# A change to a kernel

A Trainium2 kernel in raw Bass. Each change is traced through the code before it is run; then its result is given, and at the end why.

## The inputs

From the reference program:

~~~python
kernel_name = 'mk_decoder_postln_d2_seqx_r8_8bd1a4'
~~~

The reference program's inputs, by name, type and shape:

~~~text
x: float32 [2, 512, 128]
ctx_1024: float32 [2, 77, 128]
L0_attn_w_attn: float32 [384, 128]
L0_attn_b_attn: float32 [384]
L0_attn_w_proj: float32 [128, 128]
L0_attn_b_proj: float32 [128]
L0_xattn_Wq: float32 [128, 128]
L0_xattn_Wk: float32 [128, 128]
L0_xattn_Wv: float32 [128, 128]
L0_xattn_Wo: float32 [128, 128]
L0_xattn_lambda_param: float32 []
L0_xattn_ln1_g: float32 [128]
L0_xattn_ln1_b: float32 [128]
L0_xattn_ln2_g: float32 [128]
L0_xattn_ln2_b: float32 [128]
L0_xattn_ffn_w1: float32 [128, 512]
L0_xattn_ffn_b1: float32 [512]
L0_xattn_ffn_w2: float32 [512, 128]
L0_xattn_ffn_b2: float32 [128]
L0_ffn_Wr: float32 [128, 8]
L0_ffn_br: float32 [8]
L0_ffn_W1: float32 [8, 128, 128]
L0_ffn_b1: float32 [8, 128]
L0_ffn_W2: float32 [8, 128, 128]
L0_ffn_b2: float32 [8, 128]
L1_attn_time_decay: float32 [128]
L1_attn_time_first: float32 [128]
L1_attn_time_mix_k: float32 [1, 1, 128]
L1_attn_time_mix_v: float32 [1, 1, 128]
L1_attn_time_mix_r: float32 [1, 1, 128]
L1_attn_Wk: float32 [128, 128]
L1_attn_Wv: float32 [128, 128]
L1_attn_Wr: float32 [128, 128]
L1_attn_Wo: float32 [128, 128]
L1_xattn_Wq: float32 [128, 128]
L1_xattn_bq: float32 [128]
L1_xattn_Wk: float32 [128, 128]
L1_xattn_bk: float32 [128]
L1_xattn_Wv: float32 [128, 128]
L1_xattn_bv: float32 [128]
L1_xattn_Wo: float32 [128, 128]
L1_xattn_bo: float32 [128]
L1_ffn_w1_w: float32 [512, 128]
L1_ffn_w1_s: float32 [512]
L1_ffn_w2_w: float32 [512, 128]
L1_ffn_w2_s: float32 [512]
L1_ffn_h1_w: float32 [512, 512]
L1_ffn_h1_s: float32 [512]
L1_ffn_h2_w: float32 [512, 512]
L1_ffn_h2_s: float32 [512]
L1_ffn_w3_w: float32 [128, 512]
L1_ffn_w3_s: float32 [128]
~~~

## The kernel

This version passes the check below. Parts that the changes do not touch are left out, as marked.

~~~python
from contextlib import ExitStack
import concourse.bass as bass
from concourse import mybir
F32 = mybir.dt.float32
BF16 = mybir.dt.bfloat16
U32 = mybir.dt.uint32
ALU = mybir.AluOpType
ACT = mybir.ActivationFunctionType
AX = mybir.AxisListType
P = 128
NB = 2
T = 512
TT = T // P
NKEY = 77
NE = 8
TOPK = 2
NF = 4
EPS = 1e-5
VW = 32
H0, D0 = 16, 8
HX = (8, 16)
# ... lines 22 to 24 left out
NS = len(QPART)
# ... lines 26 to 28 left out
G = 4
NG0 = H0 // G
FIRST = {"q": 1, "val": 1, "split": 3, "stack": 16 * NS, "msc": TT * HX[0] // G, "mx": TT * HX[0] // G, "mt": 1,
# ... lines 32 to 39 stand in the diff
EXP_UNITS = [[(h, 0, 0)] for h in range(G)] + [[(h, 3, 0), (h, 1, 128)] for h in range(G)] \
    + [[(0, 2, 0), (1, 2, 256)], [(2, 2, 0), (3, 2, 256)]]
NX = len(EXP_UNITS)
DIAGONALS = [(T, 1)] * G + [(P, 2)] * G + [(256, 2)] * 2
# ... lines 44 to 49 stand in the diff
        items += [(n + j / NM, "max", n, j) for j in range(NM)]
# ... lines 51 to 65 stand in the diff
    def cross(L):
        groups = HX[L] // G
        out = [((f"cross_query{L}",), 11.0)]
        out += [((f"cross_max{L}", i, g), 0.5) for i in range(TT) for g in range(groups)]
        out += [((f"cross_rowmax{L}",), 7.0)]
        for g in range(groups + 1):
            if g < groups:
                out += [((f"cross_score{L}", G * g + k), 0.6) for k in (0, 1)]
            if g:
                out.append(((f"cross_values{L}", g - 1), 0.8))
            if g < groups:
                out += [((f"cross_score{L}", G * g + k), 0.6) for k in (2, 3)]
            if g:
                out += [((f"cross_den{L}", g - 1), 0.4), ((f"cross_div{L}", g - 1), 0.4)]
        return out + [((f"cross_out{L}",), 4.0)]
# ... lines 81 to 95 stand in the diff
        def sb(name, shape, dt=F32):
            return ctx.enter_context(nc.sbuf_tensor(name, shape, dt))
        def sem(name):
            return ctx.enter_context(nc.semaphore(name))
        def sems(name):
            return [sem(f"{name}_{b}") for b in range(NB)]
        w = {}
        for name, (shape, _) in LOADS.items():
# ... lines 104 to 106 left out
        center, mean, ident = (w["const"][:, P * i:P * (i + 1)] for i in range(3))
# ... lines 108 to 110 left out
        col = {name: w["cols"][:, i:i + n] for name, i, n in COLS}
# ... lines 112 to 114 left out
        qe = pair("qe", [P, T])
# ... lines 116 to 119 left out
        kstack = pair("kstack", [P, H0, T], BF16)
        work = pair("work", [P, 1792])
# ... lines 122 to 124 left out
        v0 = sb("v0", [P, NB, TT, H0, VW])
        probs = sb("probs", [P, NPROB, T])
        mx = pair("mx", [P, TT * H0])
        mt = pair("mt", [64, 2, P])
        mp = pair("mp", [64, 3, P], BF16)
        wmix = [sb(f"wmix{i}", [P, 2, P]) for i in range(3)]
        omm = sb("omm", [P, 3])
# ... lines 132 to 138 left out
        wh = [v0[:, i, :, :, :].rearrange("p a h c -> p (a h c)").rearrange("p (k n) -> p k n", k=NF)
              for i in range(2)]
        qx = [kstack[b][:, 0:8, :] for b in range(NB)]
# ... lines 142 to 147 stand in the diff
            parts = area[:, 2 * n:2 * n + 3 * n // 2].bitcast(BF16).rearrange("p (i t) -> p i t", i=3)
            return area[:, 0:n], area[:, n:2 * n], parts
        q_split = [split_tiles(work[b], T) for b in range(NB)]
        k_split = [split_tiles(wide[b], T) for b in range(NB)]
        kx_split = [(z[L][:, 0:NB * NKEY], z[L][:, NB * NKEY:2 * NB * NKEY],
                     qe[L][:, 0:3 * NB * NKEY // 2].bitcast(BF16).rearrange("p (i t) -> p i t", i=3))
                    for L in range(2)]
        psum = ctx.enter_context(nc.psum_tensor("psum", [P, 8, 512], F32))
        def bank(i):
# ... lines 157 to 164 stand in the diff
        s_load = {name: sem("load_" + name) for name in LOAD_GROUPS}
        def loaded(engine, name):
            group = next(g for g, names in LOAD_GROUPS.items() if name in names)
            n = len(LOAD_GROUPS[group]) if group != "x" else NB
            engine.wait_ge(s_load[group], 16 * n)
# ... lines 170 to 178 left out
        s_kx_val = sem("kx_value")
# ... lines 180 to 183 left out
        s_wmix = sem("wmix")
        s_small = sem("small")
        s_param = sem("param")
# ... lines 187 to 193 left out
        s_exp = sem("exp_done")
        s_mask = sem("masked")
        s_pv = sem("values_done")
        s_den = sem("denominators")
        s_rec = sem("reciprocal")
        s_div = sem("divided")
        s_proj = sems("projected")
        s_wh = sem("load_wh")
        s_z, s_cent, s_sq, s_var, s_rstd, s_aff, s_x = (
            sems(n) for n in ("residual", "centered", "squared", "variance", "rstd", "gained", "state"))
# ... lines 204 to 212 left out
                              "expert_gelu", "expert_down"))
        s_rk, s_rcp, s_rscan, s_rpool, s_rexp, s_rout = (
            sems(n) for n in ("mix_proj", "mix_copied", "mix_dve", "mix_pool", "mix_exp", "mix_out"))
# ... lines 216 to 226 stand in the diff
            def load(name):
                group = next(g for g, names in LOAD_GROUPS.items() if name in names)
                sp.dma_start(w[name][:], dram[name]).then_inc(s_load[group], 16)
            for name in ("x", "qk", "cols", "const"):
                if name == "x":
                    for b in range(NB):
                        sp.dma_start(state(b), dram["x"][:, T * b:T * (b + 1)]).then_inc(s_load["x"], 16)
# ... lines 234 to 238 left out
            def stack(dst, parts, which, d, done, split, n, value, m):
                for part in range(3):
                    if part == 0:
                        sp.wait_ge(value, m)
                    else:
                        sp.wait_ge(split, n + part + 1)
                    for s in range(NS):
                        if which[s] == part:
                            sp.dma_start(dst[d * s:d * (s + 1)], parts[:, part, :]).then_inc(done, 16)
            for u in range(2 * NB):
                b, is_key = u // 2, u % 2
                if u % 2 == 0:
                    sp.wait_ge(s_vzero, b + 1)
                else:
                    sp.wait_ge(s_zero, 8 * b + 1)
                if is_key:
# ... lines 255 to 277 stand in the diff
                              x_split[b], L * FIRST["split"], x_val[b], L + 1)
                    if step == f"cross_rowmax{L}":
                        q = qx[b] if L == 0 else qstack[b]
                        for i in range(3):
                            if i == 0:
                                sp.wait_ge(x_mval[b], L + 1)
# ... lines 284 to 290 stand in the diff
            sp.wait_ge(s_store, 16 * NB)
        @block.tensor
        def _(pe):
            loaded(pe, "x")
# ... lines 295 to 300 left out
            for L in range(2):
                pe.matmul(psum[:, 6, 256 * L:256 * L + NB * NKEY], w["xkv"][:, 2 * P * L:2 * P * L + P],
                          w["ctx"][:, :], start=True, stop=True, skip_group_check=True).then_inc(s_kx, 1)
            for b in range(NB):
                pe.wait_ge(s_qk_val, b + 1)
                for k in range(TT):
                    o = psum[:, b, P * k:P * (k + 1)]
                    pe.matmul(o, state(b)[:, P * k:P * (k + 1)], w["v0"][:, 0:P], start=True, stop=False)
                    mm = pe.matmul(o, ones, w["v0"][0:1, P:2 * P], start=False, stop=True)
                mm.then_inc(s_v0, 1)
            pe.wait_ge(s_qk_val, 3)
            for L in range(2):
                for b in range(NB):
                    o = psum[0:NKEY, 2, P * (2 * L + b):P * (2 * L + b + 1)]
                    pe.matmul(o, w["ctx"][:, NKEY * b:NKEY * (b + 1)], w["xkv"][:, 2 * P * L + P:2 * P * (L + 1)],
                              start=True, stop=L == 0)
                    if L == 1:
# ... lines 318 to 335 stand in the diff
                        pe.wait_ge(s_stack[2 * b], 16 * NS)
                        pe.wait_ge(s_stack[2 * b + 1], 16 * NS)
                        pe.wait_ge(s_zero, 7 * b + 3)
                    o = turn(kind, n, j)
                    width = P * (i + 1)
                    for k in range(nh):
# ... lines 342 to 344 left out
                        mm = pe.matmul(o[:, width * (k + 1) - P:width * (k + 1)], ident_b[:, :], mask_b[:, :],
                                       start=False, stop=True, skip_group_check=True)
                    mm.then_inc(s_msc, 1)
                if kind == "rowmax":
                    o = turn(kind, n)
                    pe.wait_ge(s_mx, NM * (n + 1))
                    pe.transpose(o[0:G * TT, 0:P], mx[n % 2][:, 0:G * TT], ident).then_inc(s_mt, 1)
                if kind == "score":
# ... lines 353 to 367 stand in the diff
                if kind in VALUE_UNITS:
# ... lines 369 to 386 stand in the diff
                    o = turn(kind, n)
                    for k in range(NG0):
# ... lines 389 to 395 stand in the diff
                if step.startswith("norm_var"):
                    pe.wait_ge(s_sq[b], int(step[-1]) + 1)
                    pe.matmul(own(b, 1), mean, sq[b][:, :], start=True, stop=True).then_inc(s_var[b], 1)
                for L in range(2):
# ... lines 400 to 405 left out
                    if step == f"cross_max{L}":
                        i, g = at
                        u = i * (HX[L] // G) + g
                        if u == 0:
                            pe.wait_ge(x_stack[b], L * FIRST["stack"] + 16 * NS)
                            pe.wait_ge(s_kx_stack, 2 * 16 * NS)
                        if u >= 4:
                            pe.wait_ge(x_mx[b], L * FIRST["mx"] + u - 3)
                        for k in range(G):
                            h = G * g + k
                            mm = pe.matmul(own(b, u % 4)[:, NKEY * k:NKEY * (k + 1)], q[:, h, P * i:P * (i + 1)],
                                           kx[L][:, h, NKEY * b:NKEY * (b + 1)], start=True, stop=True)
                        mm.then_inc(x_msc[b], 1)
# ... lines 419 to 425 stand in the diff
                            pe.wait_ge(x_maug[b], L * FIRST["maug"] + 48)
                        if h >= 2:
                            pe.wait_ge(x_exp[b], L * FIRST["exp"] + h - 1)
                        pe.matmul(own(b, h % 2)[0:NKEY, :], kx[L][:, h, NKEY * b:NKEY * (b + 1)], q[:, h, :],
                                  start=True, stop=True).then_inc(x_sc[b], 1)
                    if step == f"cross_values{L}":
                        g, = at
                        pe.wait_ge(x_exp[b], L * FIRST["exp"] + G * (g + 1))
                        if g >= 2:
                            pe.wait_ge(x_div[b], L * FIRST["div"] + g - 1)
# ... lines 436 to 442 stand in the diff
                        ng = HX[L] // G
                        loaded(pe, "xo")
                        pe.wait_ge(x_div[b], L * FIRST["div"] + ng)
                        for k in range(ng):
                            c = P * (2 * L + k)
                            mm = pe.matmul(own(b, 0), w["xo"][:, c:c + P], w4[b][:, k, :],
                                           start=k == 0, stop=k == ng - 1)
                        mm.then_inc(x_out[b], 1)
# ... lines 451 to 456 left out
                if step == "ffn_down":
                    for j in range(NF):
                        pe.wait_ge(s_relu[b], max(j + 1, 1))
                        mm = pe.matmul(own(b, 0), w["ffn"][:, P * (NF + j):P * (NF + j + 1)], w4[b][:, j, :],
# ... lines 461 to 472 left out
                if step == "expert_down":
                    for k in range(TOPK):
                        pe.wait_ge(s_egelu[b], k + 1)
                        mm = pe.matmul(own(b, 2), work[b][:, MOE * k + P:MOE * k + 2 * P], w4[b][:, k, :],
                                       start=k == 0, stop=k == TOPK - 1)
                    mm.then_inc(s_edown[b], 1)
                if step == "mix_in":
                    pe.wait_ge(s_wmix, 6)
# ... lines 481 to 485 left out
                if step == "mix_out":
                    pe.wait_ge(s_rscan[b], MIX_DVE)
                    pe.matmul(own(b, 3), w["mix"][:, 3 * P:4 * P], scratch[b][:, 7, :],
                              start=True, stop=True).then_inc(s_rout[b], 1)
# ... lines 490 to 514 stand in the diff
                    for k in range(NF):
                        mm = pe.matmul(own(b, 0), w["gate"][:, P * (2 * NF + k):P * (2 * NF + k + 1)],
                                       w4[b][:, k, :], start=k == 0, stop=k == NF - 1)
                    mm.then_inc(s_dn[b], 1)
        @block.scalar
        def _(act):
            def value_and_first(src, dst, first, bias, scale=1.0):
                if bias is None:
                    act.activation(dst, src, ACT.Copy, scale=scale)
                    return act.activation(first, src, ACT.Copy, scale=scale)
                act.activation(dst, src, ACT.Identity, bias=bias)
                return act.activation(first, src, ACT.Identity, bias=bias)
            def reciprocal(tile, chain, done):
                act.activation(tile, tile, ACT.Ln).then_inc(chain, 1)
# ... lines 529 to 531 left out
            def tables(name):
                if held[0] != name:
                    act.preload_act_table_set(name)
                    held[0] = name
            tables(LN_EXP)
            loaded(act, "cols")
            act.activation(decay[:, 0:1], col["decay"], ACT.Exp).then_inc(s_small, 1)
            act.activation(keep[:, 0:1], col["lambda"], ACT.Exp, scale=-1.0).then_inc(s_small, 1)
            for u in range(2 * NB):
                act.wait_ge(s_qk, u + 1)
                value, _, parts = (q_split, k_split)[u % 2][u // 2]
                value_and_first(bank(u), value, parts[:, 0, :], col["bq" if u % 2 == 0 else "bk"]) \
                    .then_inc(s_qk_val, 1)
            for L in range(2):
                act.wait_ge(s_kx, 2)
# ... lines 547 to 559 stand in the diff
                    v = NX * n + j
# ... lines 561 to 572 stand in the diff
                if step.startswith(("norm_var", "mix_scan", "mix_divide", "cross_score", "cross_den")):
                    tables(LN_EXP)
                if step.startswith("norm_var"):
# ... lines 576 to 581 left out
                    act.activation(rstd[b][:, :], rstd[b][:, :], ACT.Exp, scale=-0.5).then_inc(s_rstd[b], 1)
                for L in range(2):
                    if step == f"cross_query{L}":
                        act.wait_ge(x_q[b], L * FIRST["q"] + 1)
                        value, _, parts = q_split[b]
                        value_and_first(own(b, 0), value, parts[:, 0, :], None if L == 0 else col["xbq"]) \
                            .then_inc(x_val[b], 1)
# ... lines 589 to 602 stand in the diff
                        act.wait_ge(x_den[b], L * FIRST["den"] + g + 1)
                        reciprocal(den_tile(b, g), x_rec[b], 2 * (L * FIRST["den"] + g))
                if step == "ffn_up":
                    for j in range(NF):
# ... lines 607 to 609 left out
                if step == "expert_up":
                    tables("gelu_and_others")
                    for k in range(TOPK):
                        act.wait_ge(s_eup[b], k + 1)
                        act.activation(w4[b][:, k, :], own(b, k), ACT.Gelu,
                                       bias=work[b][:, MOE * k + 2 * P:MOE * k + 2 * P + 1]).then_inc(s_egelu[b], 1)
# ... lines 616 to 624 left out
                if step == "mix_scan":
                    s = scratch[b]
                    act.wait_ge(s_rscan[b], 5)
                    act.activation(s[:, 2:4, :], s[:, 2:4, :], ACT.Exp).then_inc(s_rexp[b], 1)
                    act.wait_ge(s_rpool[b], 1)
                    act.wait_ge(s_rscan[b], 6)
                    act.activation(s[:, 4:6, :], s[:, 4:6, :], ACT.Exp).then_inc(s_rexp[b], 1)
                if step == "mix_divide":
                    s = scratch[b]
                    act.wait_ge(s_rscan[b], 11)
# ... lines 635 to 653 stand in the diff
                dve.tensor_tensor(rest, value, parts[:, 0, :], ALU.subtract).then_inc(chain, 1)
                dve.wait_ge(chain, done + 1)
                dve.tensor_copy(parts[:, 1, :], rest).then_inc(chain, 1)
                dve.wait_ge(chain, done + 2)
                dve.tensor_tensor(parts[:, 2, :], rest, parts[:, 1, :], ALU.subtract).then_inc(chain, 1)
# ... lines 659 to 670 left out
            for b in range(NB):
                dve.wait_ge(s_v0, b + 1)
                dve.tensor_copy(v0[:, b, :, :, 0:D0].rearrange("p k h d -> p (k h) d"),
                                bank(b).rearrange("p (k d) -> p k d", d=D0)).then_inc(s_v0_out, 1)
            dve.wait_ge(s_small, 2)
            dve.tensor_scalar(keep[:, 1:2], keep[:, 0:1], 1.0, None, ALU.add).then_inc(s_param, 1)
            dve.wait_ge(s_param, 1)
            dve.reciprocal(keep[:, 0:1], keep[:, 1:2]).then_inc(s_param, 1)
            dve.wait_ge(s_param, 2)
            dve.tensor_scalar(keep[:, 2:3], keep[:, 0:1], -1.0, 1.0, ALU.mult, ALU.add).then_inc(s_param, 1)
            dve.tensor_scalar(decay[:, 1:2], decay[:, 0:1], -1.0, None, ALU.mult).then_inc(s_param, 1)
# ... lines 682 to 689 stand in the diff
                        for L in range(2):
                            dve.wait_ge(s_kx_val, L + 1)
                            split_rest(*kx_split[L], s_kx_split, 3 * L)
                        dve.wait_ge(s_vx, 1)
                        dve.wait_ge(s_zero, 12)
                        for L in range(2):
                            for c in range(NB):
                                o = psum[0:NKEY, 2, P * (2 * L + c):P * (2 * L + c + 1)]
                                dve.tensor_copy(vx[L][:, c, :, 0:DX[L]], o.rearrange("p (h d) -> p h d", d=DX[L])) \
                                    .then_inc(s_vx_out, 1)
                    if n >= 2 and j == 0:
# ... lines 701 to 707 stand in the diff
                    dve.wait_ge(s_mval, n + 1)
                    split_rest(mt[n % 2][0:G * TT, 0, :], mt[n % 2][0:G * TT, 1, :], mp[n % 2][0:G * TT],
# ... lines 710 to 726 stand in the diff
                    if n in (1, 2):
                        dst = qe[b] if n == 1 else z[b]
                        dve.scalar_tensor_tensor(out=dst[:, :], in0=own(b, 0), scalar=col[f"ln{n}_g"],
# ... lines 730 to 739 left out
                    else:
                        dve.tensor_tensor(state(b), own(b, 0), rstd[b][:, :], ALU.mult).then_inc(s_x[b], 1)
                for L in range(2):
                    if step == f"cross_query{L}":
                        dve.wait_ge(x_val[b], L * FIRST["val"] + 1)
                        split_rest(*q_split[b], x_split[b], L * FIRST["split"])
                    if step == f"cross_max{L}":
                        i, g = at
# ... lines 748 to 759 stand in the diff
                        dve.stream_shuffle(den_tile(b, g), own(b, 2 + g % 2), [DX[L]] * VW).then_inc(x_den[b], 1)
                    if step == f"cross_div{L}":
                        g, = at
                        dve.wait_ge(x_rec[b], 2 * (L * FIRST["den"] + g + 1))
                        if L == 0:
                            dve.scalar_tensor_tensor(out=w4[b][:, g, :], in0=own(b, 2 + g % 2),
                                                     scalar=keep[:, 2:3], in1=den_tile(b, g),
                                                     op0=ALU.mult, op1=ALU.mult).then_inc(x_div[b], 1)
# ... lines 768 to 770 left out
                    if step == f"cross_out{L}":
                        dve.wait_ge(x_out[b], L * FIRST["out"] + 1)
# ... lines 773 to 814 left out
                if step == "mix_scan":
# ... lines 816 to 833 left out
                    dve.tensor_tensor(s[:, 0, :], s[:, 0, :], s[:, 6, :], ALU.mult).then_inc(s_rscan[b], 1)
                if step == "mix_divide":
# ... lines 836 to 838 left out
                    dve.tensor_tensor(s[:, 7, :], s[:, 0, :], s[:, 2, :], ALU.mult).then_inc(s_rscan[b], 1)
                if step == "mix_out":
# ... lines 841 to 852 stand in the diff
                                             op0=ALU.mult, op1=ALU.add).then_inc(s_z[b], 1)
        @block.gpsimd
        def _(pool):
            def fill(stack, first, end, value):
                return pool.memset(stack[first:end, :, :].rearrange("p h t -> p (h t)").bitcast(F32), value)
            fill(kstack[0], 32, 64, ONES).then_inc(s_zero, 1)
            pool.wait_ge(s_zero, 1)
            fill(kstack[0], 64, P, 0.0).then_inc(s_zero, 1)
# ... lines 861 to 865 left out
            pool.memset(v0[:, :, :, :, :].rearrange("p b k h c -> p (b k h c)"), 0.0).then_inc(s_zero, 1)
# ... lines 867 to 875 left out
            fill(kstack[1], 32, 64, ONES).then_inc(s_zero, 1)
            pool.wait_ge(s_zero, 9)
            fill(kstack[1], 64, P, 0.0).then_inc(s_zero, 1)
# ... lines 879 to 882 left out
            pool.wait_ge(s_zero, 11)
            for L in range(2):
# ... lines 885 to 891 stand in the diff
                    step, m = DIAGONALS[j]
# ... lines 893 to 906 stand in the diff
                        e = pool.value_load(choice[b][0:1, k:k + 1], min_val=0, max_val=NE - 1)
                        pool.tensor_copy(work[b][:, MOE * k:MOE * (k + 1)],
                                         w["moe"][:, bass.ds(e * MOE, MOE)]).then_inc(s_pick[b], 1)
# ... lines 910 to 916 left out
                    pool.tensor_scalar(qe[b][:, :], state(b), b2s[b][:, 1:2], None, ALU.add).then_inc(s_b2s[b], 1)
# ... lines 918 to 932 left out
MOE = 2 * P + 2
# ... lines 934 to 953 left out
def laid_out(i):
# ... lines 955 to 992 left out
    mix = np.stack([i[f"L1_attn_time_mix_{k}"].reshape(P) for k in "kvr"], 1)
# ... lines 994 to 1009 left out
def kernel(**inputs):
# ... lines 1011 to 1014 left out
    arrays, dram = {}, {}
    for name, a in laid_out(inputs).items():
        a = np.ascontiguousarray(a)
        arrays[f"in_{name}"] = a
        dram[name] = nc.dram_tensor(f"in_{name}", a.shape, mybir.dt.from_np(a.dtype), kind="ExternalInput").ap()
# ... lines 1020 to 1023 left out
~~~

## The check

Each version is built for the chip and then run in the instruction-level simulator with its race detector on. The run must end, and the outputs must be finite and agree with the reference within bounds. A version can fail by a data race, a semaphore race, a deadlock, NaN or inf, wrong values, a read of memory that it has not written, or a refusal by the build. The simulator fills memory that was never written with NaN and refuses most reads of bytes that still belong to an earlier tile. The race detector takes semaphore waits and drains, with what follows from them, as order. Queue order serves between TensorE's matmuls and transposes, except in the row-tile case below; on another engine it does not order a compute instruction's write after an earlier compute instruction's read, whatever the distance. It also counts as data races, when nothing orders them, two engines on one PSUM bank and 32-partition quadrant, reads included; two matmuls from different row tiles of one tiling mode into one bank and quadrant; and two Pool instructions in which different Q7 cores both read or both write the same 16 partitions, the cores being counted from each operand's start partition. A wait on an engine's compute instruction covers its earlier compute instructions. Most reads of SBUF or PSUM bytes last written under another tensor's name are refused, padding included.

## Change 1, to the kernel above

~~~diff
--- before.py
+++ after.py
@@ -32,8 +32,9 @@
          "mval": 1, "msplit": 3, "maug": 48, "sc": HX[0], "exp": HX[0], "pv": HX[0] // G,
          "den": HX[0] // G, "div": HX[0] // G, "out": 1}
 LN_EXP = "natural_log_exp_and_others"
-RING_BANKS = (4, 5)
-OFFSET = 0.3
+SCORE_BANKS = ((0, 1, 2, 6), (5, 6))
+RING_BANKS = ((4, 5), (4,))
+OUT_BANKS = ((3, 7), (7, 7))
 NEG = -1e38
 MAX_UNITS = [(0, 0, 4), (1, 0, 2), (1, 2, 2)] + [(i, h, 1) for i in (2, 3) for h in range(G)]
 NM = len(MAX_UNITS)
@@ -44,6 +45,8 @@
 VALUE_UNITS = {"values0": range(0, 4), "values1": range(4, 8), "values2": range(8, 10)}
 NPROB = 8
 LAG = 1.95
+PACE = (13.0, 17.0)
+CAUSAL = ("max", "rowmax", "score", "values0", "values1", "values2", "denominator", "divide", "project")
 def causal_items():
     items = []
     for n in range(NB * NG0):
@@ -51,15 +54,18 @@
         items.append((n + 1 + 1.5 / NM, "rowmax", n, 0))
         parts = [("score", n, 0), ("score", n, 1), ("values1", n - 1, 0), ("score", n, 2), ("score", n, 3),
                  ("values2", n - 1, 0), ("score", n, 4), ("denominator", n - 1, 0), ("score", n, 5),
-                 ("score", n, 6), ("values0", n, 0), ("score", n, 7), ("divide", n - 1, 0), ("score", n, 8),
+                 ("score", n, 6), ("divide", n - 1, 0), ("values0", n, 0), ("score", n, 7), ("score", n, 8),
                  ("score", n, 9)]
         items += [(n + LAG + k / len(parts), *part) for k, part in enumerate(parts) if part[1] >= 0]
     last = NB * NG0 - 1
     items += [(last + LAG + 1, "values1", last, 0), (last + LAG + 1.05, "values2", last, 0)]
     items += [(last + LAG + 1.1, "denominator", last, 0), (last + LAG + 1.12, "divide", last, 0)]
     for b in range(NB):
-        items.append((NG0 * (b + 1) + LAG + 0.95 + 0.3 * (b == 1), "project", b, 0))
-    return [i[1:] for i in sorted(items, key=lambda i: i[0])]
+        items.append((PROJECT[b], "project", b, 0))
+    return [(us(at), *i) for at, *i in sorted(items, key=lambda i: i[0])]
+PROJECT = (NG0 + LAG + 0.95, 2 * NG0 + LAG + 1.25)
+def us(groups):
+    return PACE[0] * min(groups, PROJECT[0]) + PACE[1] * max(0, groups - PROJECT[0])
 def later_steps():
     def norm(n):
         return [((f"norm_mean{n}",), 2.0), ((f"norm_var{n}",), 3.2)]
@@ -81,15 +87,20 @@
     chain = norm(0) + cross(0) + norm(1) + [(("ffn_up",), 3.5), (("ffn_down",), 4.5)] + norm(2) + norm(3)
     chain += [(("route",), 3.5), (("expert_up",), 3.0), (("expert_down",), 3.0)] + norm(4)
     chain += [(("mix_in",), 7.0), (("mix_scan",), 7.0), (("mix_divide",), 2.0), (("mix_out",), 2.0)] + norm(5)
-    chain += cross(1) + norm(6) + [(("gate",), 8.0), (("hidden1",), 15.0), (("hidden2",), 15.0), (("down",), 4.5)]
-    chain += norm(7)
+    chain += cross(1) + norm(6) + [((step, j), 1.8) for step in ("gate",) for j in range(NF)]
+    chain += [((step, j, k), 0.86) for step in ("hidden1", "hidden2") for j in range(NF) for k in range(NF)]
+    chain += [(("down",), 4.5)] + norm(7)
     timed = []
     for b in range(NB):
-        at = OFFSET * b
+        at = us(PROJECT[b]) + 1.5
         for (step, *args), takes in chain:
             timed.append((at, b, (step, b, *args)))
             at += takes
-    return [step for _, _, step in sorted(timed, key=lambda x: x[:2])]
+    return timed
+def order():
+    parts = [(at, 0, (kind, n, j, "", n // NG0 if kind != "project" else n, ())) for at, kind, n, j in causal_items()]
+    parts += [(at, 1, ("", 0, 0, step, b, tuple(args))) for at, b, (step, _, *args) in later_steps()]
+    return [part for _, _, part in sorted(parts, key=lambda p: p[:2])]
 def decoder(nc, dram, out):
     ctx = ExitStack()
     with ctx:
@@ -142,6 +153,9 @@
         scratch = [kstack[b][:, :, :].rearrange("p h t -> p (h t)").bitcast(F32).rearrange("p (j t) -> p j t", t=T)
                    for b in range(NB)]
         w4 = [wide[b][:, :].rearrange("p (j t) -> p j t", t=T) for b in range(NB)]
+        xmx = [qe[b][:, 0:64] for b in range(NB)]
+        xmt = [qe[b][0:64, 64:320].rearrange("p (i t) -> p i t", i=2) for b in range(NB)]
+        xmp = [qe[b][0:64, 320:512].bitcast(BF16).rearrange("p (i t) -> p i t", i=3) for b in range(NB)]
         def state(b):
             return xs[b][:, 1:T + 1]
         def split_tiles(area, n):
@@ -157,8 +171,10 @@
             return psum[:, i, :]
         def den_tile(b, g):
             return (rstd, sq)[g % 2][b][:, :]
-        def cross_probs(b, h):
-            at = probs[:, G * b + h % G, :] if h % (2 * G) < G else scratch[b][:, G + h % G, :]
+        def cross_probs(L, b, h):
+            free = [scratch[b][:, G + i, :] for i in range(G)] + [w4[b][:, 2, :], w4[b][:, 3, :]] \
+                + [work[b][:, 0:T], work[b][:, T:2 * T]]
+            at = free[h] if L == 0 else scratch[b][:, h % (2 * G), :]
             return at[0:NKEY, :]
         def own(b, i):
             return psum[:, 4 * b + i, :]
@@ -216,11 +232,20 @@
         s_ga, s_gs, s_gb, s_gh, s_h1, s_g1, s_h2, s_g2, s_dn = (
             sems(n) for n in ("gate_a", "gate_silu", "gate_b", "gated", "hid1", "gelu1", "hid2", "gelu2", "down"))
         s_store = sem("stored")
-        items = causal_items()
-        ring = [i for i in items if i[0] in ("max", "rowmax", "project")]
-        def ring_bank(kind, n, j=0):
-            return bank(RING_BANKS[ring.index((kind, n, j)) % len(RING_BANKS)])
-        steps = later_steps()
+        course = order()
+        users = {}
+        for kind, n, j, _, b, _ in course:
+            if kind == "score":
+                banks = SCORE_BANKS[b]
+                users.setdefault(banks[(NX * n + j) % len(banks)], []).append((kind, n, j))
+        ring = [part[0:3] for part in course if part[0] in ("max", "rowmax", "project")]
+        for at, (kind, n, j) in enumerate(ring):
+            banks = RING_BANKS[(n if kind == "project" else n // NG0)]
+            users.setdefault(banks[at % len(banks)], []).append((kind, n, j))
+        def item_bank(kind, n, j=0):
+            return bank(next(i for i in users if (kind, n, j) in users[i]))
+        def out_bank(n):
+            return OUT_BANKS[n // NG0][n % 2]
         block = ctx.enter_context(nc.Block())
         @block.sync
         def _(sp):
@@ -255,23 +280,23 @@
                     stack(kstack[b], k_split[b][2], KPART, D0, s_stack[u], s_qk_split, 3 * u, s_qk_val, u + 1)
                 else:
                     stack(qstack[b], q_split[b][2], QPART, D0, s_stack[u], s_qk_split, 3 * u, s_qk_val, u + 1)
-            for kind, n, _ in items:
+            for kind, n, j, step, b, at in course:
                 if kind == "rowmax":
                     if n == 1:
                         for L in range(2):
                             sp.wait_ge(s_zero, 8)
                             stack(kx[L], kx_split[L][2], KPART, DX[L], s_kx_stack, s_kx_split, 3 * L, s_kx_val,
                                   L + 1)
-                    b, g = n // NG0, n % NG0
+                    g = n % NG0
                     sp.wait_ge(s_msplit, 3 * (n + 1))
                     for i in range(3):
                         dst = qstack[b][AUG0 + i:AUG0 + i + 1, G * g:G * (g + 1), :]
                         sp.dma_start(dst, mp[n % 2][0:G * TT, i, :]) \
                             .then_inc(s_maug, 16)
-            sp.wait_ge(s_pv, NX * NB * NG0)
-            for i in range(2):
-                sp.dma_start(wh[i], dram[f"h{i + 1}"]).then_inc(s_wh, 16)
-            for step, b, *_ in steps:
+                if step == "cross_query0" and b == 1:
+                    sp.wait_ge(s_pv, NX * NB * NG0)
+                    for i in range(2):
+                        sp.dma_start(wh[i], dram[f"h{i + 1}"]).then_inc(s_wh, 16)
                 for L in range(2):
                     if step == f"cross_query{L}":
                         stack(qx[b] if L == 0 else qstack[b], q_split[b][2], QPART, DX[L], x_stack[b],
@@ -284,7 +309,7 @@
                             else:
                                 sp.wait_ge(x_msplit[b], L * FIRST["msplit"] + i + 1)
                             dst = q[AUGX[L] + i:AUGX[L] + i + 1, :, :]
-                            sp.dma_start(dst, mp[b][0:HX[L] * TT, i, :]).then_inc(x_maug[b], 16)
+                            sp.dma_start(dst, xmp[b][0:HX[L] * TT, i, :]).then_inc(x_maug[b], 16)
                 if step == "norm_var7":
                     sp.wait_ge(s_x[b], 7)
                     sp.dma_start(out[:, T * b:T * (b + 1)], state(b)).then_inc(s_store, 16)
@@ -318,18 +343,21 @@
                         mm = pe.matmul(o, ones[:, 0:NKEY], w["xbv"][0:1, :], start=False, stop=True)
             mm.then_inc(s_vx, 1)
             def turn(kind, n, j=0):
-                at = ring.index((kind, n, j))
-                if at >= len(RING_BANKS):
-                    kind, n, j = ring[at - len(RING_BANKS)]
+                i = next(i for i in users if (kind, n, j) in users[i])
+                at = users[i].index((kind, n, j))
+                if at > 0:
+                    kind, n, j = users[i][at - 1]
                     if kind == "max":
                         pe.wait_ge(s_mx, NM * n + j + 1)
                     if kind == "rowmax":
                         pe.wait_ge(s_mval, n + 1)
+                    if kind == "score":
+                        pe.wait_ge(s_exp, NX * n + j + 1)
                     if kind == "project":
                         pe.wait_ge(s_z[n], 1)
-                return bank(RING_BANKS[at % len(RING_BANKS)])
-            for kind, n, j in items:
-                b, g = n // NG0, n % NG0
+                return bank(i)
+            for kind, n, j, step, b, at in course:
+                g = n % NG0
                 if kind == "max":
                     i, h0, nh = MAX_UNITS[j]
                     if g == 0 and j == 0:
@@ -353,15 +381,15 @@
                     v = NX * n + j
                     if j == 0:
                         pe.wait_ge(s_maug, 48 * (n + 1))
-                    if v >= 4:
-                        pe.wait_ge(s_exp, v - 3)
-                    else:
+                    o = turn(kind, n, j)
+                    if v < len(SCORE_BANKS[0]):
+                        pe.wait_ge(s_kx_val, 2)
                         pe.wait_ge(s_qk_val, 4)
                         pe.wait_ge(s_v0_out, 2)
                         pe.wait_ge(s_vx_out, 4)
                     for h, k, c in EXP_UNITS[j]:
                         width = T - P * k
-                        mm = pe.matmul(bank(v % 4)[:, c:c + width], kstack[b][:, G * g + h, P * k:P * (k + 1)],
+                        mm = pe.matmul(o[:, c:c + width], kstack[b][:, G * g + h, P * k:P * (k + 1)],
                                        qstack[b][:, G * g + h, P * k:T], start=True, stop=True,
                                        skip_group_check=True)
                     mm.then_inc(s_sc, 1)
@@ -369,18 +397,15 @@
                     units = VALUE_UNITS[kind]
                     pe.wait_ge(s_mask, NX * n + units[-1] + 1)
                     if units[0] == 0 and n >= 2:
-                        pe.wait_ge(s_div, n - 1)
-                    if n == 0 and units[0] == 0:
-                        pe.wait_ge(s_kx_val, 2)
+                        pe.wait_ge(s_div, n - 1 if n < NG0 else n)
                     blocks = [(k, h, u, c) for u in units for h, k, c in EXP_UNITS[u]]
                     for k, h, u, c in sorted(blocks):
                         width = T - P * k
-                        mm = pe.matmul(psum[VW * h:VW * (h + 1), 6 + n % 2, P * k:T], v0[:, b, k, G * g + h, :],
+                        mm = pe.matmul(psum[VW * h:VW * (h + 1), out_bank(n), P * k:T], v0[:, b, k, G * g + h, :],
                                        probs[:, (NX * n + u) % NPROB, c:c + width], start=k == 0, stop=k == 2,
                                        skip_group_check=True, tile_position=(0, VW * h))
                     mm.then_inc(s_pv, len(units))
                 if kind == "project":
-                    b = n
                     if b == 0:
                         loaded(pe, "o0")
                     pe.wait_ge(s_div, NG0 * (b + 1))
@@ -389,7 +414,6 @@
                         mm = pe.matmul(o, w["o0"][:, P * k:P * (k + 1)], w4[b][:, k, :],
                                        start=k == 0, stop=k == NG0 - 1)
                     mm.then_inc(s_proj[b], 1)
-            for step, b, *at in steps:
                 if step.startswith("norm_mean"):
                     pe.wait_ge(s_z[b], int(step[-1]) + 1)
                     pe.matmul(own(b, 0), center, z[b][:, :], start=True, stop=True).then_inc(s_cent[b], 1)
@@ -419,7 +443,7 @@
                     if step == f"cross_rowmax{L}":
                         n = TT * HX[L]
                         pe.wait_ge(x_mx[b], L * FIRST["mx"] + TT * HX[L] // G)
-                        pe.transpose(own(b, 2)[0:n, 0:P], mx[b][:, 0:n], ident).then_inc(x_mt[b], 1)
+                        pe.transpose(own(b, 2)[0:n, 0:P], xmx[b][:, 0:n], ident).then_inc(x_mt[b], 1)
                     if step == f"cross_score{L}":
                         h, = at
                         if h == 0:
@@ -436,7 +460,7 @@
                         for k in range(G):
                             h = G * g + k
                             mm = pe.matmul(own(b, 2 + g % 2)[VW * k:VW * (k + 1), :], vx[L][:, b, h, :],
-                                           cross_probs(b, h), start=True, stop=True, skip_group_check=True,
+                                           cross_probs(L, b, h), start=True, stop=True, skip_group_check=True,
                                            tile_position=(0, VW * k))
                         mm.then_inc(x_pv[b], 1)
                     if step == f"cross_out{L}":
@@ -490,25 +514,24 @@
                 if step == "gate":
                     loaded(pe, "gate")
                     pe.wait_ge(s_x[b], 6)
-                    for j in range(NF):
-                        if j >= 2:
-                            pe.wait_ge(s_gs[b], j - 1)
-                        pe.matmul(own(b, 2 * j % 4), w["gate"][:, P * j:P * (j + 1)], state(b),
-                                  start=True, stop=True).then_inc(s_ga[b], 1)
-                        if j >= 2:
-                            pe.wait_ge(s_gh[b], j - 1)
-                        pe.matmul(own(b, (2 * j + 1) % 4), w["gate"][:, P * (NF + j):P * (NF + j + 1)], state(b),
-                                  start=True, stop=True).then_inc(s_gb[b], 1)
-                for i, (name, src, ready, done, free) in enumerate((
-                        ("hidden1", 0, s_gh, s_h1, s_gh), ("hidden2", 4, s_g1, s_h2, s_g1))):
+                    j, = at
+                    if j >= 2:
+                        pe.wait_ge(s_gs[b], j - 1)
+                    pe.matmul(own(b, 2 * j % 4), w["gate"][:, P * j:P * (j + 1)], state(b),
+                              start=True, stop=True).then_inc(s_ga[b], 1)
+                    if j >= 2:
+                        pe.wait_ge(s_gh[b], j - 1)
+                    pe.matmul(own(b, (2 * j + 1) % 4), w["gate"][:, P * (NF + j):P * (NF + j + 1)], state(b),
+                              start=True, stop=True).then_inc(s_gb[b], 1)
+                for i, (name, src, ready, done) in enumerate((("hidden1", 0, s_gh, s_h1), ("hidden2", 4, s_g1, s_h2))):
                     if step == name:
-                        pe.wait_ge(s_wh, 32)
-                        for j in range(NF):
-                            if j == 0:
-                                pe.wait_ge(ready[b], NF)
-                            for k in range(NF):
-                                mm = pe.matmul(own(b, j), wh[i][:, k, P * j:P * (j + 1)],
-                                               scratch[b][:, src + k, :], start=k == 0, stop=k == NF - 1)
+                        j, k = at
+                        if j == k == 0:
+                            pe.wait_ge(s_wh, 32)
+                            pe.wait_ge(ready[b], NF)
+                        mm = pe.matmul(own(b, j), wh[i][:, k, P * j:P * (j + 1)], scratch[b][:, src + k, :],
+                                       start=k == 0, stop=k == NF - 1)
+                        if k == NF - 1:
                             mm.then_inc(done[b], 1)
                 if step == "down":
                     pe.wait_ge(s_g2[b], NF)
@@ -547,13 +570,12 @@
                 value, _, parts = kx_split[L]
                 value_and_first(psum[:, 6, 256 * L:256 * L + NB * NKEY], value, parts[:, 0, :],
                                 None if L == 0 else col["xbk"]).then_inc(s_kx_val, 1)
-            for kind, n, j in items:
-                b = n // NG0
+            for kind, n, j, step, b, at in course:
                 if kind == "rowmax":
                     act.wait_ge(s_mt, n + 1)
                     if n >= 2:
                         act.wait_ge(s_maug, 48 * (n - 1))
-                    o = ring_bank(kind, n)[0:G * TT, 0:P]
+                    o = item_bank(kind, n)[0:G * TT, 0:P]
                     value_and_first(o, mt[n % 2][0:G * TT, 0, :], mp[n % 2][0:G * TT, 0, :], None, -1.0) \
                         .then_inc(s_mval, 1)
                 if kind == "score":
@@ -561,12 +583,13 @@
                     act.wait_ge(s_sc, v + 1)
                     if v >= NPROB:
                         act.wait_ge(s_pv, v - NPROB + 1)
-                    act.activation(probs[:, v % NPROB, :], bank(v % 4), ACT.Exp, scale=float(D0) ** -0.5) \
+                    tables(LN_EXP)
+                    act.activation(probs[:, v % NPROB, :], item_bank(kind, n, j), ACT.Exp, scale=float(D0) ** -0.5) \
                         .then_inc(s_exp, 1)
                 if kind == "denominator":
                     act.wait_ge(s_den, n + 1)
+                    tables(LN_EXP)
                     reciprocal(den_tile(b, n), s_rec, 2 * n)
-            for step, b, *at in steps:
                 if step.startswith("norm_mean"):
                     act.wait_ge(s_cent[b], int(step[-1]) + 1)
                     act.activation(sq[b][:, :], own(b, 0), ACT.Square).then_inc(s_sq[b], 1)
@@ -589,14 +612,14 @@
                     if step == f"cross_rowmax{L}":
                         n = TT * HX[L]
                         act.wait_ge(x_mt[b], L * FIRST["mt"] + 1)
-                        value_and_first(own(b, 2)[0:n, 0:P], mt[b][0:n, 0, :], mp[b][0:n, 0, :], None, -1.0) \
+                        value_and_first(own(b, 2)[0:n, 0:P], xmt[b][0:n, 0, :], xmp[b][0:n, 0, :], None, -1.0) \
                             .then_inc(x_mval[b], 1)
                     if step == f"cross_score{L}":
                         h, = at
                         act.wait_ge(x_sc[b], L * FIRST["sc"] + h + 1)
                         if h >= 2 * G:
                             act.wait_ge(x_pv[b], L * FIRST["pv"] + h // G - 1)
-                        act.activation(cross_probs(b, h), own(b, h % 2)[0:NKEY, :], ACT.Exp,
+                        act.activation(cross_probs(L, b, h), own(b, h % 2)[0:NKEY, :], ACT.Exp,
                                        scale=float(DX[L]) ** -0.5).then_inc(x_exp[b], 1)
                     if step == f"cross_den{L}":
                         g, = at
@@ -635,19 +658,19 @@
                     reciprocal(s[:, 2, :], s_rexp[b], 2)
                 if step == "gate":
                     tables("silu_and_others")
-                    for j in range(NF):
-                        act.wait_ge(s_ga[b], j + 1)
-                        act.activation(w4[b][:, j, :], own(b, 2 * j % 4), ACT.Silu,
-                                       scale=col["w1_s"][:, j:j + 1]).then_inc(s_gs[b], 1)
+                    j, = at
+                    act.wait_ge(s_ga[b], j + 1)
+                    act.activation(w4[b][:, j, :], own(b, 2 * j % 4), ACT.Silu,
+                                   scale=col["w1_s"][:, j:j + 1]).then_inc(s_gs[b], 1)
                 for name, dst, ready, scale, done in (
                         ("hidden1", [scratch[b][:, 4 + j, :] for j in range(NF)], s_h1, "h1_s", s_g1),
                         ("hidden2", [w4[b][:, j, :] for j in range(NF)], s_h2, "h2_s", s_g2)):
-                    if step == name:
+                    if step == name and at[1] == NF - 1:
                         tables("gelu_and_others")
-                        for j in range(NF):
-                            act.wait_ge(ready[b], j + 1)
-                            act.activation(dst[j], own(b, j), ACT.Gelu, scale=col[scale][:, j:j + 1]) \
-                                .then_inc(done[b], 1)
+                        j = at[0]
+                        act.wait_ge(ready[b], j + 1)
+                        act.activation(dst[j], own(b, j), ACT.Gelu, scale=col[scale][:, j:j + 1]) \
+                            .then_inc(done[b], 1)
         @block.vector
         def _(dve):
             def split_rest(value, rest, parts, chain, done):
@@ -682,8 +705,8 @@
             dve.tensor_scalar(omm[:, :], col["mix"], -1.0, 1.0, ALU.mult, ALU.add).then_inc(s_param, 1)
             for b in range(NB):
                 dve.memset(xs[b][:, 0:1], 0.0).then_inc(s_param, 1)
-            for kind, n, j in items:
-                b, g = n // NG0, n % NG0
+            for kind, n, j, step, b, at in course:
+                g = n % NG0
                 if kind == "max":
                     i, h0, nh = MAX_UNITS[j]
                     if n == 1 and j == 0:
@@ -701,7 +724,7 @@
                         dve.wait_ge(s_mt, n - 1)
                     dve.wait_ge(s_msc, NM * n + j + 1)
                     width = P * (i + 1)
-                    src = ring_bank(kind, n, j)[:, 0:nh * width].rearrange("p (h k) -> p h k", h=nh)
+                    src = item_bank(kind, n, j)[:, 0:nh * width].rearrange("p (h k) -> p h k", h=nh)
                     dve.tensor_reduce(mx[n % 2][:, TT * h0 + i:TT * (h0 + nh - 1) + i + 1:TT], src, AX.X, ALU.max) \
                         .then_inc(s_mx, 1)
                 if kind == "rowmax":
@@ -710,17 +733,15 @@
                                s_msplit, 3 * n)
                 if kind == "denominator":
                     dve.wait_ge(s_pv, NX * (n + 1))
-                    dve.stream_shuffle(den_tile(b, n), bank(6 + n % 2), [D0] * VW).then_inc(s_den, 1)
+                    dve.stream_shuffle(den_tile(b, n), bank(out_bank(n)), [D0] * VW).then_inc(s_den, 1)
                 if kind == "divide":
                     dve.wait_ge(s_rec, 2 * (n + 1))
-                    dve.tensor_tensor(w4[b][:, g, :], bank(6 + n % 2), den_tile(b, n), ALU.mult) \
+                    dve.tensor_tensor(w4[b][:, g, :], bank(out_bank(n)), den_tile(b, n), ALU.mult) \
                         .then_inc(s_div, 1)
                 if kind == "project":
-                    b = n
                     dve.wait_ge(s_proj[b], 1)
-                    dve.scalar_tensor_tensor(out=z[b][:, :], in0=ring_bank(kind, n), scalar=col["bo"], in1=state(b),
+                    dve.scalar_tensor_tensor(out=z[b][:, :], in0=item_bank(kind, n), scalar=col["bo"], in1=state(b),
                                              op0=ALU.add, op1=ALU.add).then_inc(s_z[b], 1)
-            for step, b, *at in steps:
                 if step.startswith("norm_var"):
                     n = int(step[-1])
                     dve.wait_ge(s_rstd[b], n + 1)
@@ -748,12 +769,12 @@
                         u = i * (HX[L] // G) + g
                         dve.wait_ge(x_msc[b], L * FIRST["msc"] + u + 1)
                         src = own(b, u % 4)[:, 0:G * NKEY].rearrange("p (h k) -> p h k", h=G)
-                        dve.tensor_reduce(mx[b][:, TT * G * g + i:TT * (G * (g + 1) - 1) + i + 1:TT], src, AX.X, ALU.max) \
+                        dve.tensor_reduce(xmx[b][:, TT * G * g + i:TT * (G * (g + 1) - 1) + i + 1:TT], src, AX.X, ALU.max) \
                             .then_inc(x_mx[b], 1)
                     if step == f"cross_rowmax{L}":
                         n = TT * HX[L]
                         dve.wait_ge(x_mval[b], L * FIRST["mval"] + 1)
-                        split_rest(mt[b][0:n, 0, :], mt[b][0:n, 1, :], mp[b][0:n], x_msplit[b], L * FIRST["msplit"])
+                        split_rest(xmt[b][0:n, 0, :], xmt[b][0:n, 1, :], xmp[b][0:n], x_msplit[b], L * FIRST["msplit"])
                     if step == f"cross_den{L}":
                         g, = at
                         dve.wait_ge(x_pv[b], L * FIRST["pv"] + g + 1)
@@ -841,12 +862,12 @@
                     dve.wait_ge(s_rout[b], 1)
                     dve.tensor_tensor(z[b][:, :], own(b, 3), state(b), ALU.add).then_inc(s_z[b], 1)
                 if step == "gate":
-                    for j in range(NF):
-                        dve.wait_ge(s_gb[b], j + 1)
-                        dve.wait_ge(s_gs[b], j + 1)
-                        dve.scalar_tensor_tensor(out=scratch[b][:, j, :], in0=own(b, (2 * j + 1) % 4),
-                                                 scalar=col["w2_s"][:, j:j + 1], in1=w4[b][:, j, :],
-                                                 op0=ALU.mult, op1=ALU.mult).then_inc(s_gh[b], 1)
+                    j, = at
+                    dve.wait_ge(s_gb[b], j + 1)
+                    dve.wait_ge(s_gs[b], j + 1)
+                    dve.scalar_tensor_tensor(out=scratch[b][:, j, :], in0=own(b, (2 * j + 1) % 4),
+                                             scalar=col["w2_s"][:, j:j + 1], in1=w4[b][:, j, :],
+                                             op0=ALU.mult, op1=ALU.mult).then_inc(s_gh[b], 1)
                 if step == "down":
                     dve.wait_ge(s_dn[b], 1)
                     dve.scalar_tensor_tensor(out=z[b][:, :], in0=own(b, 0), scalar=col["w3_s"], in1=state(b),
@@ -885,7 +906,7 @@
                 last = pool.memset(vx[L][:, :, :, DX[L]:DX[L] + 1], 1.0)
             last.then_inc(s_zero, 1)
             pool.wait_ge(s_zero, 12)
-            for kind, n, j in items:
+            for kind, n, j, step, b, at in course:
                 if kind == "score":
                     v = NX * n + j
                     pool.wait_ge(s_exp, v + 1)
@@ -893,14 +914,16 @@
                     view = probs[:, v % NPROB, 0:step * m].rearrange("p (m s) -> p m s", s=step)[:, :, 0:P]
                     pool.affine_select(out=view, in_=view, compare_op=ALU.is_ge, fill=0.0, base=0,
                                        pattern=[[0, m], [1, P]], channel_multiplier=-1).then_inc(s_mask, 1)
-            loaded(pool, "mix")
-            pool.wait_ge(s_param, 5)
-            for i in range(3):
-                wi = w["mix"][:, P * i:P * (i + 1)]
-                pool.tensor_scalar(wmix[i][:, 0, :], wi, col["mix"][:, i:i + 1], None, ALU.mult).then_inc(s_wmix, 1)
-                pool.tensor_scalar(wmix[i][:, 1, :], wi, omm[:, i:i + 1], None, ALU.mult).then_inc(s_wmix, 1)
-            loaded(pool, "moe")
-            for step, b, *at in steps:
+                if step == "norm_mean0" and b == 0:
+                    loaded(pool, "mix")
+                    loaded(pool, "moe")
+                    pool.wait_ge(s_param, 5)
+                    for i in range(3):
+                        wi = w["mix"][:, P * i:P * (i + 1)]
+                        pool.tensor_scalar(wmix[i][:, 0, :], wi, col["mix"][:, i:i + 1], None, ALU.mult) \
+                            .then_inc(s_wmix, 1)
+                        pool.tensor_scalar(wmix[i][:, 1, :], wi, omm[:, i:i + 1], None, ALU.mult) \
+                            .then_inc(s_wmix, 1)
                 if step == "route":
                     pool.wait_ge(s_choice[b], 1)
                     for k in range(TOPK):
~~~

### Trace

1. Hunks in order.
- Constants: `SCORE_BANKS`, `RING_BANKS`, `OUT_BANKS` become per-batch; `OFFSET` goes.
- `PACE`, `PROJECT`, `us`: issue times; `CAUSAL`: a tuple of kind names; `divide` of n-1 moves ahead of `values0` of n.
- `later_steps` splits gate and hidden steps; `order()` merges both lists.
- `xmx`, `xmt`, `xmp`: views in `qe[b]` replace `mx`, `mt`, `mp` for cross.
- `cross_probs` takes `L` and uses `scratch`, `w4`, `work`.
- `course`, `users`, `ring`, `item_bank`, `out_bank` replace `items`, `ring_bank`, `steps`.
- SP: one loop; the `wh` load moves to `cross_query0` of b=1.
- PE: `turn` looks up `users`; score waits change; values use `out_bank`; gate and hidden are split.
- ACT, DVE, Pool: one loop each; table loads are added; mix weights move to `norm_mean0`.

2. Names at build. `causal_items` reads `PROJECT`, defined below it but at module level, so it exists when called. `us` likewise. `order()` makes tuples `(kind, n, j, step, b, args)`; for a later step the kind is "" and n, j are 0. In the PE loop `kind in VALUE_UNITS` is False for "", and `step` is "" for causal items, so `step.startswith(...)` is False. All loops unpack six fields. Nothing here stops the build.

3. Numbers for the banks. `EXP_UNITS` has 4 + 4 + 2 = 10 units, so NX = 10. `MAX_UNITS` has 3 + 8 = 11, so NM = 11. Groups n = 0..7; b = n // 4. Scores of batch 0 use `(0, 1, 2, 6)[(10n+j) % 4]`; scores of batch 1 use `(5, 6)[(10n+j) % 2]`, so even v go to bank 5 and odd v to bank 6. Ring items of batch 0 alternate 4, 5; those of batch 1 use 4 only. Bank 5 therefore has two kinds of user: ring items of batch 0, then scores of batch 1. Bank 6 has scores of both batches.

4. Question: does `users[i]` list the users of a bank in issue order, as `turn` needs when it takes `users[i][at - 1]` as the predecessor? The list is built in two passes. The first runs over the whole course: `if kind == "score": ... users.setdefault(banks[...], []).append((kind, n, j))`. Only afterwards does `for at, (kind, n, j) in enumerate(ring):` append the ring items. No sort follows; the next lines are `def item_bank` and `def out_bank`.
For bank 6 both users are scores, so the first pass gives course order. For bank 4 only ring items appear, so the second pass does. For bank 5 the first pass puts in the scores of n = 4..7 with even v: v = 40, 42, ..., 78, twenty entries. The ring items of batch 0 come after them, at index 20 and up.

5. First trips of the ring. `causal_items` gives `items += [(n + j / NM, "max", n, j) ...]`, so the course starts with max (0,0), (0,1), (0,2), and so on; every score starts at time n + 1.95 groups or later. ring[0] = max (0,0) goes to bank 4, `at` = 0, no wait. ring[1] = max (0,1) goes to `(4, 5)[1]` = bank 5, index 20 in `users[5]`. `at > 0`, so the predecessor is `users[5][19]` = ("score", 7, 8), v = 78. The branch `if kind == "score": pe.wait_ge(s_exp, NX * n + j + 1)` then emits a PE wait for s_exp >= 79.

6. Can s_exp reach 79 without PE passing that point? `s_exp` is incremented by the ACT activation in `kind == "score"`, after `act.wait_ge(s_sc, v + 1)`. `s_sc` comes from `mm.then_inc(s_sc, 1)` on the PE's score matmuls, which the PE loop issues after max (0,1) in its single stream. ACT also waits for `s_mt`, which needs the PE transpose. When PE meets the wait no score has been issued, so s_exp is 0. The printed `s_exp` increment has no other source, and Pool only waits on it before `affine_select`. PE waits for ACT, ACT for PE: a cycle. It holds on every schedule, since each engine runs its own instruction stream and PE cannot pass its own wait.

7. Could the max item skip `turn`? The retained line `o = turn(kind, n, j)` stands in the max branch, ahead of its matmuls, and no condition surrounds it besides the kind. The wait is emitted for max (0,1). The opposite end is wrong as well: score (4,0), v = 40, is index 0 in `users[5]` and would not wait for the last batch-0 ring item on bank 5. That possible PSUM conflict lies far beyond the stall.

8. Does anything fail before the stall? Before the course loop PE runs the unchanged q, k, kx, v0 and vx matmuls. ACT and DVE run their unchanged preambles, and the first course items are max (0,0) on bank 4 and the stuck one. DVE then waits for s_msc 2. The new buffer `xmx` and the new tiles of `cross_probs` belong to later steps, and the new `tables(LN_EXP)` calls to the score and denominator items; none of these is reached. Lines between 295 and 300 are left out but untouched.

9. Output banks. n = 0..3 use 3, 7, 3, 7; n >= 4 use 7. `pe.wait_ge(s_div, n - 1 if n < NG0 else n)`: n = 4 needs 4 divides, so group 3 is out of bank 7; n = 5 needs 5. n = 2 needs 1, freeing bank 3. Since `divide` of n-1 precedes `values0` of n in the course, batch 1 adds no cycle. Bank 3 at n = 0: the exps behind `s_mask` follow scores that waited for `s_qk_val` 4, after the last read of `bank(3)`.

10. Batch-0 later steps on banks 0..3. `norm_mean0` waits for s_z[0] >= 1, which follows `s_proj`, hence s_div >= 4, hence the values and exps of groups 0..3; this closes bank reuse there. `wmix` is produced at `norm_mean0` on Pool and awaited by `pe.wait_ge(s_wmix, 6)`.

11. Weighing. The certain fault, met first, is the order of `users[5]`: PE's second max item waits for s_exp 79 while its own scores have yet to be issued. The possible conflict on bank 5 at score (4,0) comes later and is never reached. The forecast is a deadlock at the start of the causal part.

Verdict before the run: it deadlocks (chance of passing: 3 in 100).

### Result

The version deadlocked.

~~~text
DeadlockException: Deadlock detected!
simulate(): machine quiescent with 76 timeline(s) still parked — deadlock:
  core 0 I-110: parked on SemWait { wait: SyncWait { sync_type: semaphore, id: 132, ant_name: Some("rowmax_split"), wait_mode: sem_ge_imm, wait_value: Some(3), wait_reg: None }, receive_overhead_ns: 0 }
  core 0 I-1746: parked on SemWait { wait: SyncWait { sync_type: semaphore, id: 130, ant_name: Some("rowmax_turned"), wait_mode: sem_ge_imm, wait_value: Some(1), wait_reg: None }, receive_overhead_ns: 8 }
  core 0 I-2488: parked on SemWait { wait: SyncWait { sync_type: semaphore, id: 128, ant_name: Some("max_scores"), wait_mode: sem_ge_imm, wait_value: Some(2), wait_reg: None }, receive_overhead_ns: 7 }
[cut]
~~~

## Trying a fix

Steps 4 to 6 already found this fault. `max_scores` is `s_msc`: I-2488 lacks count 2, the second max item. `rowmax_turned` 1 and `rowmax_split` 3 follow from it; the PE line is cut. `users` needs one pass in course order.

~~~diff
--- before.py
+++ after.py
@@ -235,11 +235,12 @@
         course = order()
         users = {}
+        ring = [part[0:3] for part in course if part[0] in ("max", "rowmax", "project")]
         for kind, n, j, _, b, _ in course:
             if kind == "score":
-                banks = SCORE_BANKS[b]
-                users.setdefault(banks[(NX * n + j) % len(banks)], []).append((kind, n, j))
-        ring = [part[0:3] for part in course if part[0] in ("max", "rowmax", "project")]
-        for at, (kind, n, j) in enumerate(ring):
-            banks = RING_BANKS[(n if kind == "project" else n // NG0)]
+                banks, at = SCORE_BANKS[b], NX * n + j
+            elif kind in ("max", "rowmax", "project"):
+                banks, at = RING_BANKS[b], ring.index((kind, n, j))
+            else:
+                continue
             users.setdefault(banks[at % len(banks)], []).append((kind, n, j))
         def item_bank(kind, n, j=0):
~~~

Every predecessor in `users` is now issued earlier, so max (0,1) starts bank 5 without a wait and score (4,0) waits for the last ring user there. The bank assignments stay the same. The merged loops and the new homes of the cross tiles run for the first time; printed waits appear to cover the reuse of `qe`, `work`, `w4` and `scratch`, but left-out lines could hide a race. A pass is likelier than not. Chance of passing: 77 in 100.

The patched version passed the check.

The pass confirms that the start deadlock is gone and that the merged loops, table loads and new cross tiles pass together; none was tested alone, and the patched version was not run on a chip. The patch cures the fault and gives up no hunk or bank. One place is worth tidying: in Pool's loop `step, m = DIAGONALS[j]` overwrites the loop's `step` with a number, harmless where it is compared with step names.

## Why change 1 failed

The rule, from the code, is that a wait must not depend on an increment behind it on its own engine. `turn` keeps it only if `users[i]` is in PE's issue order.

The earlier kernel kept scores on `bank(v % 4)`, apart from `RING_BANKS = (4, 5)`, and its `ring` was one issue-ordered list. A chip would hang too: the Trainium skill's hang page lists unsatisfiable semaphore waits as a cause (not run).

The trace in hindsight. Steps 4 to 6 decided it and hold, and step 8's expected DVE wait was right.

Step 7 is false where it says that score (4,0) "would not wait for the last batch-0 ring item on bank 5". That item is rowmax 3 (ring index 49). Score (4,0) runs `pe.wait_ge(s_maug, 48 * (n + 1))`, 240, which needs the DMAs of rowmax 4; these follow `s_mval` 5, after ACT's read of rowmax 3. So the conflict named there, and again in step 11, was closed even in the failing version. The patched version also makes rowmax 3 its listed predecessor.

Steps 9 and 10 lay beyond the stall; the patched version's run reached what they describe and showed no fault there.

To carry over. When a change makes two kinds of work share a bank and derives waits from a per-bank list of users, check that the list is built in the issue order of the waiting engine; take the first entry of the kind appended last and see whom it waits for.
